# A change to a kernel

A Trainium2 kernel in raw Bass. Each change is traced through the code before it is run; then its result is given, and at the end why.

## The inputs

From the reference program:

~~~python
kernel_name = 'mk_adaln_d1_jaxref_r8_bc00a9'
~~~

The reference program's inputs, by name, type and shape:

~~~text
L0_attn_hidden_states: float32 [8, 512, 128]
L0_attn_Wq: float32 [128, 128]
L0_attn_bq: float32 [128]
L0_attn_Wk: float32 [128, 128]
L0_attn_bk: float32 [128]
L0_attn_Wv: float32 [128, 128]
L0_attn_bv: float32 [128]
L0_attn_Wo: float32 [128, 128]
L0_attn_bo: float32 [128]
L0_attn_rel_emb: float32 [257, 8]
L0_attn_M: float32 [16, 8, 8]
L0_attn_z: float32 [16, 8]
L0_attn_gate_alpha: float32 []
L0_ffn_gate_w: float32 [32, 128]
L0_ffn_gate_bias: float32 [32]
L0_ffn_w_gate: float32 [32, 64, 128]
L0_ffn_w_up: float32 [32, 64, 128]
L0_ffn_w_down: float32 [32, 128, 64]
L0_ffn_sh_gate: float32 [128, 128]
L0_ffn_sh_up: float32 [128, 128]
L0_ffn_sh_down: float32 [128, 128]
L0_c: float32 [8, 128]
L0_wmod: float32 [128, 768]
~~~

## The kernel

This version passes the check below. Parts that the changes do not touch are left out, as marked.

~~~python
from contextlib import ExitStack
import numpy as np
import concourse.bass as bass
from concourse import mybir
F32 = mybir.dt.float32
BF16 = mybir.dt.bfloat16
F32R = mybir.dt.float32r
ALU = mybir.AluOpType
ACT = mybir.ActivationFunctionType
AX_X = mybir.AxisListType.X
P = 128
B, S, D = 8, 512, 128
H, HD = 16, 8
HP = H // 2
KB = S // P
QG = 32
NG = S // QG
# ... lines 18 to 22 left out
E, I, G = 32, 64, 8
TOPG, TOPK = 4, 8
BLK = E * I // P
# ... lines 26 to 38 stand in the diff
    ctx = ExitStack()
    with ctx:
        def sb(name, shape, dt=F32):
            return ctx.enter_context(nc.sbuf_tensor(name, shape, dt))
        def sem(name):
            return ctx.enter_context(nc.semaphore(name))
        ident = sb("ident", [P, P])
        identb = sb("identb", [P, P], BF16)
        wq, wk, wv, wo = (sb(n, [P, D]) for n in ("wq", "wk", "wv", "wo"))
# ... lines 48 to 61 left out
        w_router = sb("w_router", [P, E])
        b_router = sb("b_router", [P, E])
        wg_hi, wg_lo, wu_hi, wu_lo = (
            sb(n, [P, BLK + 1, P], F32R) for n in ("wg_hi", "wg_lo", "wu_hi", "wu_lo"))
        wd = sb("wd", [P, BLK + 1, P])
# ... lines 67 to 72 stand in the diff
        rstd = sb("rstd", [P, KB])
# ... lines 74 to 76 left out
        q_pc, k_pc, far_pc = (sb(n, [P, 3, S], BF16) for n in ("q_pc", "k_pc", "far_pc"))
# ... lines 78 to 84 stand in the diff
        content_op = sb("content_op", [P, 2, S], BF16)
        rel_op = sb("rel_op", [P, 2, S], BF16)
        copied = sb("copied", [P, NCOPY, KB, S], BF16)
        key_max = sb("key_max", [P, NCOPY, S], BF16)
        col_max = sb("col_max", [P, KB, NG], BF16)
        max_rows = sb("max_rows", [KB * NG, P], BF16)
# ... lines 91 to 94 left out
        qrel = sb("qrel", [P, H, S], BF16)
# ... lines 96 to 116 stand in the diff
        top1, top2 = sb("top1", [P, KB * G]), sb("top2", [P, KB * G])
# ... lines 118 to 130 left out
        combine_pc = sb("combine_pc", [P, KB, 3, E], BF16)
# ... lines 132 to 140 left out
        ps = ctx.enter_context(nc.psum_tensor("ps", [P, 8, 512], F32))
        bank = [ps[:, n, :] for n in range(8)]
# ... lines 143 to 153 left out
        x_in, var_done, rstd_done, h_done, h_turned, h_t_done = (
            sem(n) for n in ("x_in", "var_done", "rstd_done", "h_done", "h_turned", "h_t_done"))
# ... lines 156 to 160 left out
        neg_part_done, neg_exp_done, sigma_done, linear_mm, linear_halves = (
            sem(n) for n in ("neg_part_done", "neg_exp_done", "sigma_done", "linear_mm", "linear_halves"))
        prep_chain, out_chain = sem("prep_chain"), sem("out_chain")
        operands_a, scores_a, scores_copied, half_maxima, key_maxima = (
            sem(n) for n in ("operands_a", "scores_a", "scores_copied", "half_maxima", "key_maxima"))
        max_turned, group_maxima, col_max_turned, max_rows_done, max_in = (
            sem(n) for n in ("max_turned", "group_maxima", "col_max_turned", "max_rows_done", "max_in"))
        handed_over, scores_b, exps, pv_done = (sem(n) for n in ("handed_over", "scores_b", "exps", "pv_done"))
        res_in, ctx_copied_a, ctx_copied_v, ctx_turned = (
            sem(n) for n in ("res_in", "ctx_copied_a", "ctx_copied_v", "ctx_turned"))
        comb_done, comb_turned, comb_t_done, attn_mm, attn_t_done, attn_turned, residual_done = (
            sem(n) for n in ("comb_done", "comb_turned", "comb_t_done", "attn_mm", "attn_t_done", "attn_turned",
                             "residual_done"))
        var2_done, rstd2_done, h2_done, h2_turned, h2_t_done, h2_split = (
            sem(n) for n in ("var2_done", "rstd2_done", "h2_done", "h2_turned", "h2_t_done", "h2_split"))
        logits_done, sigmoid_done, combine_done, combine_turned, combine_t_done = (
            sem(n) for n in ("logits_done", "sigmoid_done", "combine_done", "combine_turned", "combine_t_done"))
# ... lines 178 to 183 stand in the diff
                   max_stored]
# ... lines 185 to 198 left out
        RUNS = [(0, 3, 0, 0), (3, 2, 1, 0), (5, 1, 2, 0)]
# ... lines 200 to 217 stand in the diff
        block = ctx.enter_context(nc.Block())
        @block.sync
        def _(sp):
            def load(pairs, done):
                for dst, src in pairs:
                    sp.dma_start(dst, src).then_inc(done, 16)
            def load_x(b):
                sp.dma_start(x_pre[:], a["x"][bass.ds(b, 1)].rearrange("o (n p) d -> p (o n) d", p=P)
                             ).then_inc(x_in, 16)
            def load_for_output(b):
                sp.wait_ge(pv_done, ONE + NU * (b + 1))
                sp.nop(nofuse=True)
                sp.dma_start(x_res, a["x"][bass.ds(b, 1)].rearrange("o (n p) d -> p (o n) d", p=P)).then_inc(res_in, 16)
# ... lines 231 to 249 left out
            def load_stacks(b):
                sp.wait_ge(pieces_stored, ONE + 16 * N_STORES * (b + 1))
                sp.nop(nofuse=True)
                sp.wait_ge(scores_b, ONE + KB * NG * b)
                for s in range(2):
                    for r, (pq, _) in enumerate(PIECES):
                        rows = slice(SLOT * s + HD * r, SLOT * s + HD * (r + 1))
                        sp.dma_start(qst[rows, :, s, :], q_dram[0, pq].rearrange("(d a s) q -> s d a q", d=HD, s=2)[s]
                                     ).then_inc(stacks_in, 16)
                    for r, n, pq, pk in RUNS:
                        rows = slice(SLOT * s + HD * r, SLOT * s + HD * (r + n))
                        for dst, keys in ((kst, k_dram[0]), (kst_far, k_dram[1])):
                            sp.dma_start(dst[rows], keys[pk:pk + n].rearrange("r (d a s) q -> s (r d) a q", d=HD, s=2)[s]
                                         ).then_inc(stacks_in, 16)
                        sp.dma_start(qrel[rows].rearrange("p h q -> p (h q)"),
                                     q_dram[1 + s, pq].rearrange("(d h) q -> d (h q)", d=HD).unsqueeze(0).broadcast_to(
                                         [n, HD, H * S])).then_inc(stacks_in, 16)
            def load_maxima(b):
                sp.wait_ge(max_in, ONE + 32 * b)
                sp.nop(nofuse=True)
                sp.wait_ge(max_rows_done, b + 1)
                for a2 in range(2):
                    for s in range(2):
                        sp.dma_start(max_dram[s].rearrange("(c a) g q -> a c g q", a=2)[a2],
                                     max_rows[:, (2 * a2 + s) * QG:(2 * a2 + s + 1) * QG]).then_inc(max_stored, 16)
                sp.wait_ge(max_stored, ONE + 64 * (b + 1))
                sp.nop(nofuse=True)
                for s in range(2):
                    sp.dma_start(qst[SLOT * s + MROW:SLOT * s + MROW + 1, :, s, :],
                                 max_dram[s:s + 1].rearrange("s a g q -> s a (g q)")).then_inc(max_in, 16)
# ... lines 280 to 286 stand in the diff
            load(table_loads, tables_in)
            load(expert_loads, experts_in)
            store_pieces(0)
            sp.wait_ge(pool_set, POOL_SETS)
# ... lines 291 to 306 stand in the diff
        def _(pool):
# ... lines 308 to 361 left out
        def _(act):
# ... lines 363 to 374 left out
            def bias_k(b):
                act.wait_ge(far_pieces_done, ONE + b)
                act.wait_ge(k_mm, b + 1)
                act.activation(k_t[:], bank[3], ACT.Identity, bias=bk[:]).then_inc(k_biased, 1)
            def copy_lead(b):
                act.wait_ge(q_pieces_done, b + 1)
                act.wait_ge(lead_stored, ONE + 16 * b)
                act.copy(q_lead[:], q_pc[:, 0, :].rearrange("p (j i) -> p i j", i=H)).then_inc(lead_copied, 1)
# ... lines 383 to 394 stand in the diff
                    if n % UNIT == 0:
                        act.wait_ge(pv_done, ONE + NU * b + max(u - 1, 0))
                    act.wait_ge(scores_b, ONE + KB * NG * b + n + 1)
                    q0 = QG * (g % UNIT)
                    act.activation(probs[:, u % 2, :, q0:q0 + QG], bank[n % NT].rearrange("p (h q) -> p h q", q=QG),
                                   ACT.Exp, scale=SCORE_SCALE).then_inc(exps, 1)
                    if prepare_next and n == TURN_H:
                        turned_h(b + 1)
                    if prepare_next and n == MM_Q:
                        bias_q(b + 1)
                    if prepare_next and n == MM_K:
                        bias_k(b + 1)
# ... lines 407 to 465 stand in the diff
            dve.wait_ge(vec_set, 1)
# ... lines 467 to 483 left out
            def cut_table():
                const_link(dve.tensor_copy(rel_piece, rel32))
                const_link(dve.tensor_scalar(rel[:], rel_piece, piece_mask[:, 0:1], None, ALU.mult))
                for piece in (1, 2):
# ... lines 488 to 490 left out
                    ins = dve.scalar_tensor_tensor(rel[:], rel_piece, piece_mask[:, piece:piece + 1], rel[:],
# ... lines 492 to 513 left out
                def link(ins):
                    nonlocal count
                    count += 1
                    ins.then_inc(prep_chain, 1)
                    dve.wait_ge(prep_chain, PREP_LINKS * b + count)
# ... lines 519 to 532 left out
                def split(src, pc, done):
                    link(dve.tensor_copy(pc[:, 0, :], src[:]))
                    link(dve.tensor_tensor(rest[:], src[:], pc[:, 0, :], ALU.subtract))
                    link(dve.tensor_copy(pc[:, 1, :], rest[:]))
                    dve.tensor_tensor(pc[:, 2, :], rest[:], pc[:, 1, :], ALU.subtract).then_inc(done, 1)
# ... lines 538 to 582 left out
            def group_halves(b, g):
# ... lines 584 to 586 left out
                if g >= NCOPY:
                    dve.wait_ge(max_turned, NG * b + g - NCOPY + 1)
                dve.wait_ge(half_maxima, NG * b + g + 1)
                dve.tensor_tensor(key_max[:, g % NCOPY, :], half[:, 0, :], half[:, 1, :], ALU.max).then_inc(key_maxima, 1)
            def group_reduce(b, g):
# ... lines 592 to 605 stand in the diff
                    count += 1
                    ins.then_inc(out_chain, 1)
                    dve.wait_ge(out_chain, OUT_LINKS * b + count)
                def combine_heads():
# ... lines 610 to 613 left out
                    link(dve.tensor_tensor(comb.rearrange("p n (h d) -> p (n h) d", d=HD), local[:, :, 0:HD],
                                           den_inv[:].unsqueeze(2).broadcast_to([P, KB * H, HD]), ALU.mult))
# ... lines 616 to 624 stand in the diff
                    dve.wait_ge(sigmoid_done, b + 1)
                    link(dve.tensor_tensor(biased[:], score[:], b_router[:].unsqueeze(1).broadcast_to([P, KB, E]),
# ... lines 627 to 659 left out
                def weigh_experts():
# ... lines 661 to 667 left out
                    link(dve.tensor_copy(combine_pc[:, :, 0, :], combine[:]))
                    link(dve.tensor_tensor(combine_rest[:], combine[:], combine_pc[:, :, 0, :], ALU.subtract))
# ... lines 670 to 688 stand in the diff
                    if maxima_next and h == DVE_AT["hand"]:
                        hand_over(b + 1)
                    if h == DVE_AT["residual"]:
                        residual()
                        variance(link, x1, var2_done)
# ... lines 694 to 732 stand in the diff
            hand_over(0)
            for k in range(1, NG + LAG):
                if k <= NG:
                    group_halves(0, k - 1)
                if k >= LAG:
# ... lines 738 to 747 stand in the diff
            for m in range(6):
                last = pe.matmul(ps[:, 0, B * m:B * (m + 1)], wmod[:, D * m:D * (m + 1)], silu_c, start=True, stop=True)
            last.then_inc(mod_mm, 1)
            def turn(dst, src, identity):
                for n in range(KB):
                    last = pe.transpose(dst(n), src(n), identity)
# ... lines 754 to 761 stand in the diff
                pe.matmul(bank[3], w[:], h_t[:], start=True, stop=True).then_inc(done, 1)
            def project_v(b):
                pe.wait_ge(k_biased, b + 1)
                for n in range(KB):
                    last = pe.matmul(cut(bank[3], n), cut(h_t, n), wv[:], start=True, stop=True)
                last.then_inc(v_mm, 1)
            def linear_half(b, half):
# ... lines 769 to 772 left out
                else:
                    pe.wait_ge(linear_halves, ONE + 2 * b + 1)
                for n in range(2):
# ... lines 776 to 788 stand in the diff
                    last = pe.matmul(dst, cut(keys[:, 0, :], kb), content_op[:, g % 2, :], start=True,
                                     stop=not near(kb, g), skip_group_check=True)
                    for u in range(2 if near(kb, g) else 0):
                        t0 = P * kb - (QG * g + H * u) + S - 1
                        last = pe.matmul(dst.rearrange("p (h q) -> p h q", q=QG)[:, :, H * u:H * (u + 1)],
                                         rel_lead[:, t0:t0 + P], rel_op[:, g % 2, 256 * u:256 * (u + 1)],
# ... lines 795 to 811 stand in the diff
                dst = bank[n % NT]
                if n >= NT:
                    pe.wait_ge(exps, ONE + KB * NG * b + n - NT + 1)
                keys = kst if near(kb, g) else kst_far
                for hp in range(HP):
                    last = pe.matmul(dst[:, 2 * QG * hp:2 * QG * (hp + 1)], cut(keys[:, hp, :], kb),
# ... lines 818 to 820 left out
                for j in range(0, QG if near(kb, g) else 0, 2):
                    q0 = QG * g + j
                    t0 = P * kb - q0 + S - 1
# ... lines 824 to 836 stand in the diff
                        last = pe.matmul(ps[32 * j:32 * (j + 1), 4 + c, QU * half:QU * (half + 1)],
                                         v_ones[:, kb, 4 * c + j, :], probs[:, u % 2, 4 * c + j, :],
                                         start=(u == 0), stop=(kb == KB - 1), tile_position=(0, 32 * j),
# ... lines 840 to 855 stand in the diff
                        project(b + 1, wk, q_biased, k_mm)
                    if prepare_next and n == MM_V:
                        project_v(b + 1)
                    if prepare_next and n == MM_LIN0:
# ... lines 860 to 879 stand in the diff
                        pe.wait_ge(ctx_copied_v, 2 * b + 2)
                        for n in range(KB):
                            for c in range(4):
                                last = pe.transpose(cut(bank[4 + n], c), cut(ctx_t[:, c, :], n), ident[:])
# ... lines 884 to 943 stand in the diff
# ... lines 944 to 948 left out
# ... lines 949 to 955 stand in the diff
            pe.wait_ge(consts_ready, 4)
# ... lines 957 to 967 stand in the diff
    by_dim = lambda w: np.asarray(w).reshape(H, HD, -1).transpose(1, 0, 2).reshape(D, -1)
# ... lines 969 to 986 left out
    down = np.asarray(v["L0_ffn_w_down"]).transpose(0, 2, 1).reshape(BLK, P, D)
    down = np.concatenate([down, t(v["L0_ffn_sh_down"])[None]], 0).transpose(1, 0, 2)
# ... lines 989 to 1003 left out
        "sel": np.tile(np.eye(E, dtype=f), (3, 1)),
# ... lines 1005 to 1019 left out
~~~

## The check

Each version is built for the chip and then run in the instruction-level simulator with its race detector on. The run must end, and the outputs must be finite and agree with the reference within bounds. A version can fail by a data race, a semaphore race, a deadlock, NaN or inf, wrong values, a read of memory that it has not written, or a refusal by the build. The simulator fills memory that was never written with NaN and refuses most reads of bytes that still belong to an earlier tile.

## Change 1, to the kernel above

~~~diff
--- before.py
+++ after.py
@@ -26,13 +26,15 @@
 BIG = 3.0e38
 SCORE_SCALE = float(1.0 / np.sqrt(np.float32(HD)))
 NT = 3
+NLEAD = 2
+TURN_BANK, TAIL_BANK = 2, 3
 UNIT = 8
 NU = KB * NG // UNIT
 QU = QG * UNIT
-NGATED = 6
+NGATED = 2
 NCOPY = 2
 ONE = 1
-PREP_LINKS, OUT_LINKS = 18, 27
+PREP_LINKS, OUT_LINKS = 18, 26
 def near(kb, g):
     return abs(kb - g * QG // P) <= 1
 def build(nc, a, out):
@@ -67,6 +69,7 @@
         sel32 = sb("sel32", [3 * E, E])
         sel = sb("sel", [3 * E, E, I], BF16)
         x_pre = sb("x_pre", [P, KB, D])
+        v_new = x_pre
         mod_pre = sb("mod_pre", [P, 2])
         stats = sb("stats", [P, KB, 6])
         mean_var = sb("mean_var", [P, KB, 2])
@@ -78,7 +81,6 @@
         q_even, q_odd = sb("q_even", [P, 3, S], BF16), sb("q_odd", [P, 3, S], BF16)
         q_lead = sb("q_lead", [P, H, 2 * NG], BF16)
         sigma = sb("sigma", [P, S])
-        v_new = sb("v_new", [P, KB, D])
         linear_new = sb("linear_new", [P, KB, D])
         linear_den = sb("linear_den", [P, KB, H])
         lead = sb("lead", [P, H, 2 * NG], BF16)
@@ -96,21 +98,21 @@
         probs = sb("probs", [P, 2, H, QU])
         spare = probs[:].rearrange("p a h q -> p (a h q)")
         ctx_t = spare[:, 0:4 * S].rearrange("p (a q) -> p a q", a=4)
+        comb_t, attn_t, h2_t = ctx_t[:, 0, :], ctx_t[:, 1, :], ctx_t[:, 3, :]
+        h2_nat = spare[:, 2 * S:3 * S].rearrange("p (n d) -> p n d", d=D)
         comb = spare[:, 4 * S:5 * S].rearrange("p (n d) -> p n d", d=D)
-        comb_t = spare[:, 5 * S:6 * S]
-        gated = spare[:, 0:NGATED * S].rearrange("p (a q) -> p a q", a=NGATED)
-        silu_g = spare[:, 6 * S:8 * S].rearrange("p (a q) -> p a q", a=2)
+        x_res = spare[:, 5 * S:6 * S].rearrange("p (n d) -> p n d", d=D)
+        gated = spare[:, 6 * S:8 * S].rearrange("p (a q) -> p a q", a=NGATED)
+        silu_g = spare[:, 8 * S:10 * S].rearrange("p (a q) -> p a q", a=2)
         inner = spare[:, 10 * S:12 * S].rearrange("p (a q) -> p a q", a=2)
-        attn_t, y_t = spare[:, 8 * S:9 * S], spare[:, 9 * S:10 * S]
-        h2_nat = spare[:, 12 * S:13 * S].rearrange("p (n d) -> p n d", d=D)
-        h2_t = spare[:, 13 * S:14 * S]
-        x_res = spare[:, 14 * S:15 * S].rearrange("p (n d) -> p n d", d=D)
-        combine_t = spare[0:3 * E, 15 * S:15 * S + S // 2].bitcast(BF16)
+        y_t = spare[:, 12 * S:13 * S]
         h2_hi, h2_lo = sb("h2_hi", [P, S], F32R), sb("h2_lo", [P, S], F32R)
         mod_post = sb("mod_post", [P, 5])
         linear = sb("linear", [P, KB, D])
         den_inv = sb("den_inv", [P, KB * H])
-        x1 = sb("x1", [P, KB, D])
+        x1, x_keep = sb("x1", [P, KB, D]), sb("x_keep", [P, KB, D])
+        mod_y = sb("mod_y", [P, 1])
+        combine_t = sb("combine_t", [3 * E, S], BF16)
         score = sb("score", [P, KB, E])
         biased = sb("biased", [P, KB, E])
         pair_hi, pair_lo = sb("pair_hi", [P, KB * G, 2]), sb("pair_lo", [P, KB * G, 2])
@@ -178,6 +180,7 @@
         gate_mm, up_mm, spread_mm, silu_done, gated_done, inner_done, down_mm = (
             sem(n) for n in ("gate_mm", "up_mm", "spread_mm", "silu_done", "gated_done", "inner_done", "down_mm"))
         y_t_done, y_turned, x2_done, stored = (sem(n) for n in ("y_t_done", "y_turned", "x2_done", "stored"))
+        kept, h2_rounded = sem("kept"), sem("h2_rounded")
         carried = [h_done, x2_done, q_copies_done, stacks_in, operands_a, scores_b, pieces_stored, scores_a,
                    col_max_turned, max_in, exps, pv_done, comb_done, sigma_done, h_turned, far_pieces_done,
                    stored, linear_halves, linear_mm, handed_over, lead_copied, lead_stored,
@@ -200,18 +203,12 @@
         N_STACK = 2 * (len(PIECES) + 3 * len(RUNS))
         N_MAX = 2
         TURN_H, MM_Q, MM_K, MM_V, EXP_NEG, MM_LIN0, MM_LIN1 = 18, 21, 26, 34, 37, 42, 48
-        PE_AT = dict(context=2, comb=6, attn=8, attn_turn=10, h2=15, route=18, weights=25)
-        ACT_AT = dict(comb=6, attn=8, h2=15, route=18, weights=26)
-        DVE_AT = dict(comb=4, hand=8, residual=10, norm=13, split=17, rank=19, choose=19, weigh=23)
-        GATES, WEIGHTS = 9, 12
-        SECOND_NORM = 7
-        SLOTS = GATES + BLK + 2
-        weighted_at = {k: [] for k in range(SLOTS)}
-        for n in range(BLK + 1):
-            k = max(WEIGHTS, GATES + n + 1)
-            while len(weighted_at[k]) == 2:
-                k += 1
-            weighted_at[k].append(n)
+        PE_AT = dict(context=1, comb=4, attn=5, attn_turn=7, h2=13, route=16)
+        ACT_AT = dict(comb=4, attn=5, h2=13, route=16)
+        DVE_AT = dict(comb=1, hand=3, residual=8, norm=10, rank=17, choose=20, weigh=23)
+        FIRST_BLOCK = 1
+        SECOND_NORM = 4
+        SLOTS = FIRST_BLOCK + BLK + 2
         VALUES = (1, 3, 5, 7)
         POOL_SETS, VEC_SETS = 6, 4
         LAG = 2
@@ -280,7 +277,7 @@
             def store_out(b):
                 sp.wait_ge(x2_done, ONE + b + 1)
                 sp.nop(nofuse=True)
-                sp.dma_start(out[bass.ds(b, 1)].rearrange("o (n p) d -> p (o n) d", p=P), x1[:]).then_inc(stored, 16)
+                sp.dma_start(out[bass.ds(b, 1)].rearrange("o (n p) d -> p (o n) d", p=P), x_keep[:]).then_inc(stored, 16)
             load(mod_loads, mod_in)
             load_x(0)
             load(first_loads, first_in)
@@ -291,16 +288,20 @@
             sp.wait_ge(vec_set, VEC_SETS)
             load_stacks(0)
             load_maxima(0)
-            with sp.Fori(0, B - 1) as t:
-                sp.wait_ge(h_turned, ONE + t + 1)
+            def one_batch(b):
+                sp.wait_ge(handed_over, ONE + 2 * b + 1)
                 sp.nop(nofuse=True)
-                load_x(t + 1)
-                store_pieces(t + 1)
-                load_for_output(t)
-                load_stacks(t + 1)
-                load_maxima(t + 1)
-                store_out(t)
+                load_x(b + 1)
+                store_pieces(b + 1)
+                load_for_output(b)
+                load_stacks(b + 1)
+                load_maxima(b + 1)
+            one_batch(0)
+            with sp.Fori(1, B - 1) as t:
+                one_batch(t)
+                store_out(t - 1)
             load_for_output(B - 1)
+            store_out(B - 2)
             store_out(B - 1)
             sp.wait_ge(stored, ONE + 16 * B)
         @block.gpsimd
@@ -383,12 +384,12 @@
             def exp_negative(b):
                 act.wait_ge(neg_part_done, b + 1)
                 act.activation(sigma[:], sigma[:], ACT.Exp).then_inc(neg_exp_done, 1)
-            def copy_scores(b, g):
-                if g >= NCOPY:
+            def copy_scores(b, g, tiles):
+                if g >= NCOPY and 0 in tiles:
                     act.wait_ge(key_maxima, NG * b + g - NCOPY + 1)
-                for kb in range(KB):
+                for kb in tiles:
                     act.wait_ge(scores_a, ONE + KB * NG * b + KB * g + kb + 1)
-                    act.copy(copied[:, g % NCOPY, kb, :], bank[(KB * g + kb) % NT]).then_inc(scores_copied, 1)
+                    act.copy(copied[:, g % NCOPY, kb, :], bank[(KB * g + kb) % NLEAD]).then_inc(scores_copied, 1)
             def attend(b, prepare_next):
                 for n in range(KB * NG):
                     kb, g, u = n // NG, n % NG, n // UNIT
@@ -407,59 +408,74 @@
                         copy_lead(b + 1)
                     if prepare_next and n == EXP_NEG:
                         exp_negative(b + 1)
-            def after_attend(b, maxima_next):
+            def gate_block(f, n):
+                act.wait_ge(gate_mm, (BLK + 1) * f + n + 1)
+                if n >= 2:
+                    act.wait_ge(gated_done, (BLK + 1) * f + n - 1)
+                act.activation(silu_g[:, n % 2, :], bank[4], ACT.Silu).then_inc(silu_done, 1)
+            def scale_output(f):
+                act.wait_ge(kept, 2 * f + 1)
+                act.wait_ge(down_mm, (BLK + 1) * (f + 1))
+                act.activation(y_t, bank[7], ACT.Identity, scale=mod_y[:, 0:1]).then_inc(y_t_done, 1)
+            def after_attend(b, feed, maxima_next):
                 act.wait_ge(pv_done, ONE + NU * (b + 1))
                 for c in range(2):
                     act.copy(ctx_t[:, c, :], bank[4 + c]).then_inc(ctx_copied_a, 1)
                 def steps(h):
                     if h == ACT_AT["comb"]:
                         act.wait_ge(comb_turned, b + 1)
-                        act.copy(comb_t, bank[4]).then_inc(comb_t_done, 1)
+                        act.copy(comb_t, bank[TAIL_BANK]).then_inc(comb_t_done, 1)
                     if h == ACT_AT["attn"]:
                         act.wait_ge(attn_mm, b + 1)
-                        act.activation(attn_t, bank[5], ACT.Identity, bias=mod_post[:, 4:5],
+                        act.activation(attn_t, bank[TAIL_BANK], ACT.Identity, bias=mod_post[:, 4:5],
                                        scale=mod_post[:, 0:1]).then_inc(attn_t_done, 1)
                     if h == ACT_AT["h2"]:
                         act.wait_ge(h2_turned, b + 1)
-                        act.activation(h2_t, bank[6], ACT.Identity, bias=mod_post[:, 1:2],
+                        act.activation(h2_t, bank[TAIL_BANK], ACT.Identity, bias=mod_post[:, 1:2],
                                        scale=mod_post[:, 2:3]).then_inc(h2_t_done, 1)
                     if h == ACT_AT["route"]:
                         act.wait_ge(logits_done, b + 1)
-                        act.activation(score[:], ps[:, 7, 0:KB * E].rearrange("p (n e) -> p n e", e=E),
+                        act.activation(score[:], ps[:, TAIL_BANK, 0:KB * E].rearrange("p (n e) -> p n e", e=E),
                                        ACT.Sigmoid).then_inc(sigmoid_done, 1)
-                    if h == ACT_AT["weights"]:
-                        act.wait_ge(combine_turned, b + 1)
-                        act.copy(combine_t, bank[6].bitcast(BF16)[0:3 * E, 0:S]).then_inc(combine_t_done, 1)
                 for k in range(SLOTS):
-                    steps(2 * k)
+                    n = k - FIRST_BLOCK
+                    steps(3 * k)
                     if maxima_next and k < NG:
-                        copy_scores(b + 1, k)
-                    steps(2 * k + 1)
-                    if GATES <= k <= GATES + BLK:
-                        n = k - GATES
-                        act.wait_ge(gate_mm, (BLK + 1) * b + n + 1)
-                        if n >= 2:
-                            act.wait_ge(gated_done, (BLK + 1) * b + n - 1)
-                        act.activation(silu_g[:, n % 2, :], bank[4], ACT.Silu).then_inc(silu_done, 1)
-                act.wait_ge(down_mm, (BLK + 1) * (b + 1))
-                act.activation(y_t, bank[7], ACT.Identity, scale=mod_post[:, 3:4]).then_inc(y_t_done, 1)
+                        copy_scores(b + 1, k, (0, 1))
+                    steps(3 * k + 1)
+                    if feed and 0 <= n <= BLK:
+                        gate_block(b - 1, n)
+                    if maxima_next and k < NG:
+                        copy_scores(b + 1, k, (2, 3))
+                    steps(3 * k + 2)
+                if feed:
+                    scale_output(b - 1)
+                act.wait_ge(combine_turned, b + 1)
+                act.copy(combine_t[:], bank[TAIL_BANK].bitcast(BF16)[0:3 * E, 0:S]).then_inc(combine_t_done, 1)
+            def feed_last(f):
+                for n in range(BLK + 1):
+                    gate_block(f, n)
+                scale_output(f)
             turned_h(0)
             bias_q(0)
             bias_k(0)
             copy_lead(0)
             exp_negative(0)
             for g in range(NG):
-                copy_scores(0, g)
+                copy_scores(0, g, range(KB))
             act.wait_ge(experts_in, 16 * len(expert_loads))
             act.copy(wg_hi[:], wg32).then_inc(experts_hi, 1)
             act.copy(wu_hi[:], wu32).then_inc(experts_hi, 1)
             act.wait_ge(tables_in, 16 * len(table_loads))
             act.copy(sel[:], sel32[:].unsqueeze(2).broadcast_to([3 * E, E, I])).then_inc(consts_ready, 1)
-            with act.Fori(0, B - 1) as t:
+            attend(0, True)
+            after_attend(0, False, True)
+            with act.Fori(1, B - 1) as t:
                 attend(t, True)
-                after_attend(t, True)
+                after_attend(t, True, True)
             attend(B - 1, False)
-            after_attend(B - 1, False)
+            after_attend(B - 1, True, False)
+            feed_last(B - 1)
         @block.vector
         def _(dve):
             dve.memset(v_ones[:], 0.0).then_inc(vec_set, 1)
@@ -592,14 +608,43 @@
                 if g == 0:
                     dve.wait_ge(col_max_turned, ONE + b)
                 dve.wait_ge(max_turned, NG * b + g + 1)
-                dve.tensor_reduce(col_max[:, :, g], bank[3].bitcast(BF16)[:, 0:KB * P].rearrange(
+                dve.tensor_reduce(col_max[:, :, g], bank[TURN_BANK].bitcast(BF16)[:, 0:KB * P].rearrange(
                     "p (c k) -> p c k", k=P), AX_X, ALU.max).then_inc(group_maxima, 1)
             def negate_maxima(b):
                 dve.wait_ge(max_stored, ONE + 64 * b)
                 dve.wait_ge(col_max_turned, ONE + b + 1)
-                dve.tensor_scalar(max_rows[:], bank[3].bitcast(BF16)[0:KB * NG, 0:P], -1.0, None,
+                dve.tensor_scalar(max_rows[:], bank[TURN_BANK].bitcast(BF16)[0:KB * NG, 0:P], -1.0, None,
                                   ALU.mult).then_inc(max_rows_done, 1)
-            def after_attend(b, maxima_next):
+            def gate_block(f, n):
+                e = (BLK + 1) * f + n
+                dve.wait_ge(silu_done, e + 1)
+                dve.wait_ge(up_mm, e + 1)
+                dve.tensor_tensor(gated[:, n % NGATED, :], bank[5], silu_g[:, n % 2, :],
+                                  ALU.mult).then_inc(gated_done, 1)
+            def weigh_block(f, n):
+                if n >= 2:
+                    dve.wait_ge(down_mm, (BLK + 1) * f + n - 1)
+                dve.wait_ge(gated_done, (BLK + 1) * f + n + 1)
+                dve.wait_ge(spread_mm, BLK * f + n + 1)
+                dve.tensor_tensor(inner[:, n % 2, :], bank[6], gated[:, n % NGATED, :],
+                                  ALU.mult).then_inc(inner_done, 1)
+            def add_output(f):
+                dve.wait_ge(kept, 2 * f + 2)
+                dve.wait_ge(y_turned, f + 1)
+                dve.tensor_tensor(x_keep[:], bank[6].rearrange("p (n d) -> p n d", d=D), x_keep[:],
+                                  ALU.add).then_inc(x2_done, 1)
+            def split(b, feed):
+                dve.wait_ge(h2_t_done, b + 1)
+                if feed:
+                    dve.wait_ge(up_mm, (BLK + 1) * b)
+                dve.tensor_copy(h2_hi[:], h2_t).then_inc(h2_rounded, 1)
+                dve.wait_ge(h2_rounded, b + 1)
+                dve.tensor_tensor(h2_lo[:], h2_t, h2_hi[:], ALU.subtract).then_inc(h2_split, 1)
+            def keep(f):
+                dve.wait_ge(stored, ONE + 16 * f)
+                dve.tensor_copy(mod_y[:], mod_post[:, 3:4]).then_inc(kept, 1)
+                dve.tensor_copy(x_keep[:], x1[:]).then_inc(kept, 1)
+            def after_attend(b, feed, maxima_next):
                 count = 0
                 def link(ins):
                     nonlocal count
@@ -616,9 +661,8 @@
                     dve.tensor_tensor(comb, comb, linear[:], ALU.add).then_inc(comb_done, 1)
                 def residual():
                     dve.wait_ge(res_in, 16 * (b + 1))
-                    dve.wait_ge(stored, ONE + 16 * b)
                     dve.wait_ge(attn_turned, b + 1)
-                    dve.tensor_tensor(x1[:], bank[5].rearrange("p (n d) -> p n d", d=D), x_res,
+                    dve.tensor_tensor(x1[:], bank[TAIL_BANK].rearrange("p (n d) -> p n d", d=D), x_res,
                                       ALU.add).then_inc(residual_done, 1)
                     dve.wait_ge(residual_done, b + 1)
                 def rank_groups():
@@ -670,19 +714,6 @@
                     link(dve.tensor_copy(combine_pc[:, :, 1, :], combine_rest[:]))
                     dve.tensor_tensor(combine_pc[:, :, 2, :], combine_rest[:], combine_pc[:, :, 1, :],
                                       ALU.subtract).then_inc(combine_done, 1)
-                def gate_block(n):
-                    e = (BLK + 1) * b + n
-                    dve.wait_ge(silu_done, e + 1)
-                    dve.wait_ge(up_mm, e + 1)
-                    dve.tensor_tensor(gated[:, n % NGATED, :], bank[5], silu_g[:, n % 2, :],
-                                      ALU.mult).then_inc(gated_done, 1)
-                def weigh_block(n):
-                    if n >= 2:
-                        dve.wait_ge(down_mm, (BLK + 1) * b + n - 1)
-                    dve.wait_ge(gated_done, (BLK + 1) * b + n + 1)
-                    dve.wait_ge(spread_mm, BLK * b + n + 1)
-                    dve.tensor_tensor(inner[:, n % 2, :], bank[6], gated[:, n % NGATED, :],
-                                      ALU.mult).then_inc(inner_done, 1)
                 def steps(h):
                     if h == DVE_AT["comb"]:
                         combine_heads()
@@ -694,39 +725,44 @@
                     if h == DVE_AT["norm"]:
                         dve.wait_ge(rstd2_done, b + 1)
                         normalise(x1, h2_nat, h2_done)
-                    if h == DVE_AT["split"]:
-                        dve.wait_ge(h2_t_done, b + 1)
-                        link(dve.tensor_copy(h2_hi[:], h2_t))
-                        dve.tensor_tensor(h2_lo[:], h2_t, h2_hi[:], ALU.subtract).then_inc(h2_split, 1)
                     if h == DVE_AT["rank"]:
                         rank_groups()
                     if h == DVE_AT["choose"]:
                         choose_experts()
                     if h == DVE_AT["weigh"]:
                         weigh_experts()
+                if feed:
+                    dve.wait_ge(kept, 2 * b)
                 batch_columns(mod_post, 2, 5, b)
                 dve.wait_ge(pv_done, ONE + NU * (b + 1))
                 for c in range(2, 4):
                     dve.tensor_copy(ctx_t[:, c, :], bank[4 + c]).then_inc(ctx_copied_v, 1)
                 for k in range(SLOTS):
-                    steps(2 * k)
+                    n = k - FIRST_BLOCK
+                    steps(3 * k)
                     if maxima_next and 1 <= k <= NG:
                         group_halves(b + 1, k - 1)
-                    steps(2 * k + 1)
+                    steps(3 * k + 1)
                     if maxima_next and LAG <= k < NG + LAG:
                         group_reduce(b + 1, k - LAG)
                     if maxima_next and k == NG + LAG:
                         negate_maxima(b + 1)
-                    if GATES <= k <= GATES + BLK:
-                        gate_block(k - GATES)
-                    for n in weighted_at[k]:
-                        if n < BLK:
-                            weigh_block(n)
-                dve.wait_ge(y_turned, b + 1)
-                dve.tensor_tensor(x1[:], bank[6].rearrange("p (n d) -> p n d", d=D), x1[:],
-                                  ALU.add).then_inc(x2_done, 1)
+                    if feed and 0 <= n <= BLK:
+                        gate_block(b - 1, n)
+                    steps(3 * k + 2)
+                    if feed and 0 <= n < BLK:
+                        weigh_block(b - 1, n)
+                split(b, feed)
+                if feed:
+                    add_output(b - 1)
                 if count != OUT_LINKS:
                     raise ValueError(f"OUT_LINKS is {count}")
+            def feed_last(f):
+                for n in range(BLK + 1):
+                    gate_block(f, n)
+                    if n < BLK:
+                        weigh_block(f, n)
+                add_output(f)
             prepare(0, first=True)
             dve.wait_ge(tables_in, 16 * len(table_loads))
             dve.tensor_copy(rel_lead[:], rel_lead32).then_inc(rel_lead_ready, 1)
@@ -738,10 +774,16 @@
                     group_reduce(0, k - LAG)
             negate_maxima(0)
             cut_table()
-            with dve.Fori(0, B - 1) as t:
+            prepare(1)
+            after_attend(0, False, True)
+            with dve.Fori(1, B - 1) as t:
+                keep(t - 1)
                 prepare(t + 1)
-                after_attend(t, True)
-            after_attend(B - 1, False)
+                after_attend(t, True, True)
+            keep(B - 2)
+            after_attend(B - 1, True, False)
+            keep(B - 1)
+            feed_last(B - 1)
         @block.tensor
         def _(pe):
             pe.wait_ge(silu_c_done, 1)
@@ -754,8 +796,11 @@
                 return last
             def cut(tile, n):
                 return tile[:, P * n:P * (n + 1)]
-            def turn_h(b):
+            def turn_h(b, after=None):
                 pe.wait_ge(h_done, ONE + b + 1)
+                if after is not None:
+                    pe.nop(nofuse=True)
+                    pe.wait_ge(combine_t_done, after)
                 turn(lambda n: cut(bank[3], n), lambda n: x_pre[:, n, :], ident[:]).then_inc(h_turned, 1)
             def project(b, w, before, done):
                 pe.wait_ge(before, b + 1)
@@ -776,13 +821,14 @@
                     last = pe.matmul(ps[:, 3, (D + H) * n:(D + H) * (n + 1)], cut(sigma, 2 * half + n), mz[:],
                                      start=True, stop=True)
                 last.then_inc(linear_mm, 1)
-            def lead_scores(b, g):
-                pe.wait_ge(operands_a, ONE + 2 * NG * b + 2 * g + 2)
-                for kb in range(KB):
+            def lead_scores(b, g, tiles):
+                if 0 in tiles:
+                    pe.wait_ge(operands_a, ONE + 2 * NG * b + 2 * g + 2)
+                for kb in tiles:
                     n = KB * g + kb
-                    dst = bank[n % NT]
-                    if n >= NT:
-                        pe.wait_ge(scores_copied, KB * NG * b + n - NT + 1)
+                    dst = bank[n % NLEAD]
+                    if n >= NLEAD:
+                        pe.wait_ge(scores_copied, KB * NG * b + n - NLEAD + 1)
                     else:
                         pe.wait_ge(exps, ONE + KB * NG * b)
                     keys = k_pc if near(kb, g) else far_pc
@@ -795,17 +841,15 @@
                                          start=False, stop=(u == 1), skip_group_check=True)
                     last.then_inc(scores_a, 1)
             def turn_maxima(b, g):
-                if g == 0:
-                    pe.wait_ge(linear_halves, ONE + 2 * (b + 1))
-                else:
+                if g > 0:
                     pe.wait_ge(group_maxima, NG * b + g)
                 pe.wait_ge(key_maxima, NG * b + g + 1)
-                turn(lambda c: cut(bank[3].bitcast(BF16), c), lambda c: cut(key_max[:, g % NCOPY, :], c),
+                turn(lambda c: cut(bank[TURN_BANK].bitcast(BF16), c), lambda c: cut(key_max[:, g % NCOPY, :], c),
                      identb[:]).then_inc(max_turned, 1)
             def turn_col_max(b):
                 pe.wait_ge(group_maxima, NG * (b + 1))
                 pe.nop(nofuse=True)
-                pe.transpose(bank[3].bitcast(BF16)[0:KB * NG, 0:P], col_max[:].rearrange("p c g -> p (c g)"),
+                pe.transpose(bank[TURN_BANK].bitcast(BF16)[0:KB * NG, 0:P], col_max[:].rearrange("p c g -> p (c g)"),
                              identb[:]).then_inc(col_max_turned, 1)
             def full_scores(b, n):
                 kb, g = n // NG, n % NG
@@ -824,13 +868,14 @@
                     last = pe.matmul(by_query[:, :, j:j + 2], rel[:, t0:t0 + P], qrel[:, :, q0:q0 + 2],
                                      start=False, stop=(j == QG - 2), skip_group_check=True)
                 last.then_inc(scores_b, 1)
-            def values(b, u, quarters):
+            def values(b, u, quarters, fed):
                 kb, half = u // 2, u % 2
                 if u == 0 and 0 in quarters:
                     pe.wait_ge(handed_over, ONE + 2 * b + 2)
                     pe.nop(nofuse=True)
-                    pe.wait_ge(x2_done, ONE + b)
-                    pe.nop(nofuse=True)
+                    if fed is not None:
+                        pe.wait_ge(x2_done, ONE + fed)
+                        pe.nop(nofuse=True)
                 pe.wait_ge(exps, ONE + KB * NG * b + UNIT * (u + 1))
                 for c in quarters:
                     for j in range(4):
@@ -840,16 +885,16 @@
                                          skip_group_check=True)
                 if 3 in quarters:
                     last.then_inc(pv_done, 1)
-            def attend(b, prepare_next):
+            def attend(b, prepare_next, fed=None):
                 pe.wait_ge(stacks_in, ONE + 16 * N_STACK * (b + 1))
                 pe.nop(nofuse=True)
                 pe.wait_ge(max_in, ONE + 16 * N_MAX * (b + 1))
                 for n in range(KB * NG):
                     full_scores(b, n)
                     if n >= UNIT and n % UNIT in VALUES:
-                        values(b, n // UNIT - 1, [VALUES.index(n % UNIT)])
+                        values(b, n // UNIT - 1, [VALUES.index(n % UNIT)], fed)
                     if prepare_next and n == TURN_H:
-                        turn_h(b + 1)
+                        turn_h(b + 1, None if fed is None else b)
                     if prepare_next and n == MM_Q:
                         project(b + 1, wq, h_t_done, q_mm)
                     if prepare_next and n == MM_K:
@@ -860,20 +905,40 @@
                         linear_half(b + 1, 0)
                     if prepare_next and n == MM_LIN1:
                         linear_half(b + 1, 1)
-                values(b, NU - 1, range(4))
-            def after_attend(b, maxima_next):
-                def two_part_product(dst, w_hi, w_lo):
-                    pe.matmul(dst, w_lo, h2_hi[:], start=True, stop=False)
-                    pe.matmul(dst, w_hi, h2_lo[:], start=False, stop=False)
-                    return pe.matmul(dst, w_hi, h2_hi[:], start=False, stop=True)
-                def down(n):
-                    if n < BLK:
-                        pe.wait_ge(inner_done, BLK * b + n + 1)
-                        src = inner[:, n % 2, :]
-                    else:
-                        pe.wait_ge(gated_done, (BLK + 1) * (b + 1))
-                        src = gated[:, n % NGATED, :]
-                    pe.matmul(bank[7], wd[:, n, :], src, start=(n == 0), stop=(n == BLK - 1)).then_inc(down_mm, 1)
+                values(b, NU - 1, range(4), fed)
+            def two_part_product(dst, w_hi, w_lo):
+                pe.matmul(dst, w_lo, h2_hi[:], start=True, stop=False)
+                pe.matmul(dst, w_hi, h2_lo[:], start=False, stop=False)
+                return pe.matmul(dst, w_hi, h2_hi[:], start=False, stop=True)
+            def gate_block(f, n):
+                if n >= 1:
+                    pe.wait_ge(silu_done, (BLK + 1) * f + n)
+                else:
+                    pe.wait_ge(h2_split, f + 1)
+                two_part_product(bank[4], wg_hi[:, n, :], wg_lo[:, n, :]).then_inc(gate_mm, 1)
+            def up_block(f, n):
+                if n >= 1:
+                    pe.wait_ge(gated_done, (BLK + 1) * f + n)
+                two_part_product(bank[5], wu_hi[:, n, :], wu_lo[:, n, :]).then_inc(up_mm, 1)
+            def spread_block(f, n):
+                if n == 0:
+                    pe.wait_ge(combine_t_done, f + 1)
+                else:
+                    pe.wait_ge(inner_done, BLK * f + n)
+                pe.matmul(bank[6], sel[:, 2 * n:2 * n + 2, :].rearrange("p e i -> p (e i)"), combine_t[:],
+                          start=True, stop=True).then_inc(spread_mm, 1)
+            def down_block(f, n):
+                if n < BLK:
+                    pe.wait_ge(inner_done, BLK * f + n + 1)
+                    src = inner[:, n % 2, :]
+                else:
+                    pe.wait_ge(gated_done, (BLK + 1) * (f + 1))
+                    src = gated[:, n % NGATED, :]
+                pe.matmul(bank[7], wd[:, n, :], src, start=(n == 0), stop=(n == BLK)).then_inc(down_mm, 1)
+            def turn_output(f):
+                pe.wait_ge(y_t_done, f + 1)
+                turn(lambda n: cut(bank[6], n), lambda n: cut(y_t, n), ident[:]).then_inc(y_turned, 1)
+            def after_attend(b, feed, maxima_next):
                 def steps(h):
                     if h == PE_AT["context"]:
                         pe.wait_ge(ctx_copied_a, 2 * b + 2)
@@ -884,60 +949,66 @@
                         last.then_inc(ctx_turned, 1)
                     if h == PE_AT["comb"]:
                         pe.wait_ge(comb_done, ONE + b + 1)
-                        turn(lambda n: cut(bank[4], n), lambda n: comb[:, n, :], ident[:]).then_inc(comb_turned, 1)
+                        turn(lambda n: cut(bank[TAIL_BANK], n), lambda n: comb[:, n, :], ident[:]).then_inc(comb_turned, 1)
                     if h == PE_AT["attn"]:
                         pe.wait_ge(comb_t_done, b + 1)
-                        pe.matmul(bank[5], wo[:], comb_t, start=True, stop=True).then_inc(attn_mm, 1)
+                        pe.matmul(bank[TAIL_BANK], wo[:], comb_t, start=True, stop=True).then_inc(attn_mm, 1)
                     if h == PE_AT["attn_turn"]:
                         pe.wait_ge(attn_t_done, b + 1)
-                        turn(lambda n: cut(bank[5], n), lambda n: cut(attn_t, n), ident[:]).then_inc(attn_turned, 1)
+                        turn(lambda n: cut(bank[TAIL_BANK], n), lambda n: cut(attn_t, n), ident[:]).then_inc(attn_turned, 1)
                     if h == PE_AT["h2"]:
                         pe.wait_ge(h2_done, b + 1)
-                        turn(lambda n: cut(bank[6], n), lambda n: h2_nat[:, n, :], ident[:]).then_inc(h2_turned, 1)
+                        turn(lambda n: cut(bank[TAIL_BANK], n), lambda n: h2_nat[:, n, :], ident[:]).then_inc(h2_turned, 1)
                     if h == PE_AT["route"]:
                         pe.wait_ge(h2_t_done, b + 1)
                         for n in range(KB):
-                            last = pe.matmul(ps[:, 7, E * n:E * (n + 1)], cut(h2_t, n), w_router[:],
+                            last = pe.matmul(ps[:, TAIL_BANK, E * n:E * (n + 1)], cut(h2_t, n), w_router[:],
                                              start=True, stop=True)
                         last.then_inc(logits_done, 1)
-                    if h == PE_AT["weights"]:
-                        pe.wait_ge(combine_done, b + 1)
-                        turn(lambda n: bank[6].bitcast(BF16)[0:3 * E, P * n:P * (n + 1)],
-                             lambda n: combine_pc[:, n, :, :].rearrange("p s e -> p (s e)"),
-                             identb[:]).then_inc(combine_turned, 1)
                 for k in range(SLOTS):
-                    steps(2 * k)
+                    n = k - FIRST_BLOCK
+                    steps(3 * k)
                     if maxima_next and k < NG:
-                        lead_scores(b + 1, k)
-                    steps(2 * k + 1)
+                        lead_scores(b + 1, k, (0, 1))
+                    steps(3 * k + 1)
+                    if feed and 0 <= n <= BLK:
+                        gate_block(b - 1, n)
+                    if maxima_next and k < NG:
+                        lead_scores(b + 1, k, (2,))
+                    if feed and 0 <= n <= BLK:
+                        up_block(b - 1, n)
+                    if maxima_next and k < NG:
+                        lead_scores(b + 1, k, (3,))
+                    steps(3 * k + 2)
+                    if feed and 0 <= n < BLK:
+                        spread_block(b - 1, n)
+                    if feed and 1 <= n <= BLK:
+                        down_block(b - 1, n - 1)
                     if maxima_next and LAG <= k < NG + LAG:
                         turn_maxima(b + 1, k - LAG)
                     if maxima_next and k == NG + LAG:
                         turn_col_max(b + 1)
-                    if GATES <= k <= GATES + BLK:
-                        n = k - GATES
-                        if n >= 1:
-                            pe.wait_ge(silu_done, (BLK + 1) * b + n)
-                        else:
-                            pe.wait_ge(h2_split, b + 1)
-                        two_part_product(bank[4], wg_hi[:, n, :], wg_lo[:, n, :]).then_inc(gate_mm, 1)
-                        if n >= 1:
-                            pe.wait_ge(gated_done, (BLK + 1) * b + n)
-                        two_part_product(bank[5], wu_hi[:, n, :], wu_lo[:, n, :]).then_inc(up_mm, 1)
-                    for n in weighted_at[k]:
-                        if n < BLK:
-                            if n == 0:
-                                pe.wait_ge(combine_t_done, b + 1)
-                            else:
-                                pe.wait_ge(inner_done, BLK * b + n)
-                            pe.matmul(bank[6], sel[:, 2 * n:2 * n + 2, :].rearrange("p e i -> p (e i)"), combine_t,
-                                      start=True, stop=True).then_inc(spread_mm, 1)
-                        if 1 <= n < BLK:
-                            down(n - 1)
-                down(BLK)
-                down(BLK - 1)
-                pe.wait_ge(y_t_done, b + 1)
-                turn(lambda n: cut(bank[6], n), lambda n: cut(y_t, n), ident[:]).then_inc(y_turned, 1)
+                if feed:
+                    down_block(b - 1, BLK)
+                pe.wait_ge(combine_done, b + 1)
+                turn(lambda n: bank[TAIL_BANK].bitcast(BF16)[0:3 * E, P * n:P * (n + 1)],
+                     lambda n: combine_pc[:, n, :, :].rearrange("p s e -> p (s e)"),
+                     identb[:]).then_inc(combine_turned, 1)
+                if feed:
+                    turn_output(b - 1)
+                pe.wait_ge(h2_split, b + 1)
+            def feed_last(f):
+                pe.wait_ge(x2_done, ONE + f)
+                pe.nop(nofuse=True)
+                for n in range(BLK + 1):
+                    gate_block(f, n)
+                    up_block(f, n)
+                    if n < BLK:
+                        spread_block(f, n)
+                    if n >= 1:
+                        down_block(f, n - 1)
+                down_block(f, BLK)
+                turn_output(f)
             pe.wait_ge(first_in, 16 * len(first_loads))
             turn_h(0)
             project(0, wq, h_t_done, q_mm)
@@ -949,7 +1020,7 @@
             pe.wait_ge(rel_lead_ready, 1)
             for k in range(NG + LAG):
                 if k < NG:
-                    lead_scores(0, k)
+                    lead_scores(0, k, range(KB))
                 if k >= LAG:
                     turn_maxima(0, k - LAG)
             turn_col_max(0)
@@ -957,11 +1028,14 @@
             pe.wait_ge(vec_set, VEC_SETS)
             pe.wait_ge(tables_in, 16 * len(table_loads))
             pe.wait_ge(experts_in, 16 * len(expert_loads))
-            with pe.Fori(0, B - 1) as t:
-                attend(t, True)
-                after_attend(t, True)
-            attend(B - 1, False)
-            after_attend(B - 1, False)
+            attend(0, True)
+            after_attend(0, False, True)
+            with pe.Fori(1, B - 1) as t:
+                attend(t, True, t - 1)
+                after_attend(t, True, True)
+            attend(B - 1, False, B - 2)
+            after_attend(B - 1, True, False)
+            feed_last(B - 1)
 def _layouts(v):
     f = np.float32
     t = lambda w: np.ascontiguousarray(np.asarray(w).T)
~~~

### Trace

1. Hunks in order.
- Constants: `NLEAD = 2`, `TURN_BANK, TAIL_BANK = 2, 3`, `NGATED` 6 to 2, `OUT_LINKS` 27 to 26.
- `v_new = x_pre`. Most `probs` overlays move (`comb_t`, `attn_t`, `h2_t`, `h2_nat`, `x_res`, `gated`, `silu_g`, `y_t`). New: `x_keep`, `mod_y`, `combine_t`; new semaphores `kept`, `h2_rounded`.
- Slots: three steps per k, `SLOTS` = 1+16+2 = 19.
- SP: `load_x` waits on `handed_over`; stores lag one batch and read `x_keep`.
- ACT, DVE, PE: the experts of b-1 run inside `after_attend(b)`; `feed_last` drains batch 7. Lead scores use banks 0 and 1, maxima turns bank 2, the tail chain bank 3.

2. Overlays. `probs` is 2·16·256 = 8192 floats = 16S. Used: ctx 0-4S, comb 4S, x_res 5S, gated 6-8S, silu 8-10S, inner 10-12S, y_t 12S. Inside ctx: comb_t 0, attn_t 1, h2_nat 2, h2_t 3. Is a ctx column overwritten before PE transposes it? comb_t is written after `comb_turned`, h2_nat after the residual and h2_t after `h2_turned`, all later than `ctx_turned`. No clash.

3. Could the next exp overwrite live overlays? The exp waits on `scores_b`, so on PE. Before `attend(b+1)` PE has issued `turn_output` and passed `pe.wait_ge(h2_split, b + 1)`. The skill's TensorE page says matmuls complete in program order, so the y_t, gated and inner reads are over. The h2_t read by DVE is covered by `h2_split`. x_res was read earlier on DVE, before `residual_done`.

4. Banks 4-7: does the first fed block hit heads still being read? PE context is h=1 (k=0). At k=1, `steps(4)` waits `comb_done, ONE + b + 1`, and only then does `gate_block(b-1, 0)` write bank 4. DVE has consumed the heads by then, so banks 5, 6 and 7 are free too.

5. Values of batch b write banks 4-7 after `x2_done >= ONE + fed`. For b=1, fed=0: value 1, already there, and nothing was fed in batch 0. For b=2, fed=1: value 2, raised by `add_output(0)`. For b=7, fed=6: value 7, from `add_output(5)`. That is the last bank 6 reader each time. `feed_last(7)` waits for 8, from `add_output(6)`. Bank 7 was read by `scale_output` before `y_t_done`.

6. Bank 3. Tail chain: comb turn, ACT copy, `comb_t_done`, attn matmul, ACT, `attn_t_done`, turn, DVE residual, `h2_done`, turn, ACT, `h2_t_done`, router, sigmoid, `combine_done`, turn, ACT copy. Every rewrite follows its reader's semaphore. Next, `turn_h(b+1)` waits `combine_t_done >= b`; for b=1 that is 1, raised in `after_attend(0)`. For b=0 no tail has run. Start of the tail: the linear halves were read in `prepare(b+1)`, ahead of `comb_done` on DVE as far as the printed order tells; those lines are left out.

7. Bank 2: the removed `linear_halves` wait belonged to bank 3. `turn_maxima(b+1, 0)` follows the lead score that waits for all exps of b, so the third score bank is read out. `full_scores(b+1, 2)` follows `max_in`, which follows `max_rows_done`, the last reader. Banks 0 and 1: each tile from n=2 on waits `scores_copied` n-2+1, matching two slots. The last copies are covered by the maxima chain.

8. Counts inside the experts. gated slot n%2: DVE writes n after its own weigh n-2, known complete through the `gated_done` wait in weigh n-1. silu slot: `gated_done >= n-1`. inner slot: `down_mm >= n-1`. Down order is 0..15, then 16 with gated[0]; `stop=(n == BLK)` now matches the last. In n=0 of a new f, gated[0] was read by PE in down 16, before the new `up_mm`. In `feed_last`, silu n=0 waits on a gate matmul that follows `x2_done`. All hold.

9. Deadlock, slot k=2 with feed. PE: tiles 0,1; attn_turn; gate 1 (silu 1); tile 2; up 1 (gated 1); tile 3; spread 1 (inner 1); down 0; turn_maxima(0) (key_maxima 1). Every need came from DVE or ACT at k=1. DVE then reduces 0, gates 1, adds the residual at h=8, weighs 1. k=3: DVE norm at h=10 needs rstd2, from unprinted code placed by `SECOND_NORM` 4; PE there needs `gated_done` 2, given at k=2. The old offset (norm at k=6, number 7) is the same distance. k=17: gate 16, down 15, turn_maxima(15); k=18: column maxima and negation. ACT: rank input h=16 precedes DVE h=17. No cycle found.

10. `kept`. `keep(f)` waits `stored >= ONE + 16f`. f=0: 1, preset. f=1: SP has `store_out(0)` at the end of t=1. f=7: `store_out(6)` after the loop, its x2_done being 8. `after_attend(b)` waits `kept >= 2b` before `batch_columns` and the new x1, so both copies are done. `scale_output` waits 2f+1, the mod_y copy, first of two ordered DVE increments; `add_output` waits 2f+2.

11. `split`: h2_hi rewritten after `up_mm >= 17b`, the last reader of batch b-1. `h2_rounded >= b+1` orders the same-engine read. One link went, and 27-1 = 26. combine_t is rewritten after `combine_turned`, behind all spreads on PE.

12. `v_new = x_pre`. Does anything still need the old x_pre when v is written? v comes after `v_mm`, which follows the h turn. When may x(b+1) land? SP waits `handed_over >= ONE + 2b + 1`, the first of batch b's two increments (values wait for +2). This is safe if the first one marks the v copy. The body of `hand_over` is left out, so it stays open, though nothing printed contradicts it. Hand-over runs in the previous batch, so no cycle arises.

13. Space: v_new frees 2 KiB, x_keep adds 2 KiB, combine_t 1 KiB, mod_y 4 bytes. Growth is small, and the total cannot be formed. Operands: the combine_t copy goes from PSUM to bf16 SBUF on ACT, as before. Waits with register values start at 1 or more, since the fed loop begins at 1.

14. Weighing: no printed line gives a fault. The riskiest access is the DMA into `x_pre` against the last read of `v_new`, closed by `sp.wait_ge(handed_over, ONE + 2 * b + 1)` if the v copy increments first; failing that, a data race would be met first. The expected result is a pass.

Verdict before the run: it passes the check (chance of passing: 77 in 100).

### Result

The version passed the check. It also gave the right result on a Trainium2 chip.

## Why change 1 passed

A near version failed with a data race:

~~~text
PsumBankConflict: PSUM bank conflict (core 0): DVE READ(ps) and the earlier PE WRITE(ps) both use PSUM bank 6, partitions 0-31, and nothing orders them: the earlier instruction is PE instruction #13306 and engine DVE is only synchronized with PE instructions through #13299.
Prior Instruction I-9780 :  PE Matmult wait:S[combine_t_done]>=8 out=[dt.float32@ps_set+3072:[[4096, 128], [1, 512]]] in=[dt.bfloat16@combine_t_set:[[512, 96], [1, 512]], dt.bfloat16@sel_set:[[2048, 96], [1, 128]]] start_tensor_calc=True stop_tensor_calc=True tile_size=(128, 128) tile_position=(0, 0)  update:S[spread_mm]++1
[cut]
~~~

From that version to this one:

~~~diff
--- before.py
+++ after.py
@@ -999,4 +999,6 @@
                 pe.wait_ge(h2_split, b + 1)
             def feed_last(f):
+                pe.wait_ge(x2_done, ONE + f)
+                pe.nop(nofuse=True)
                 for n in range(BLK + 1):
                     gate_block(f, n)
~~~

The place most easily broken is bank 6 on entry to `feed_last(7)`. There DVE's `add_output(6)` reads `bank[6]`, and PE's `spread_block(7, 0)` writes it next.

On DVE, `split(b, feed)` is issued before `add_output(b - 1)`. `h2_split` at 8 therefore says nothing about that add. The other wait before the spread, `pe.wait_ge(combine_t_done, f + 1)`, is raised by ACT's copy out of bank 3. Neither covers the read of bank 6.

In this version `pe.wait_ge(x2_done, ONE + f)` waits for 1 + 7 = 8. That is the preset 1 plus `add_output` of batches 0 to 6, so the read is over. Inside the fed batches the same job is done in `values` by `pe.wait_ge(x2_done, ONE + fed)`. The last batch has no later `values` call, so it needs its own wait.

The near version lacks exactly these two lines. Its message names bank 6, a DVE read, and the PE matmul with `wait:S[combine_t_done]>=8` and `update:S[spread_mm]++1`, which is `spread_block(7, 0)`. The message does not print the reader's instruction; `add_output(6)` is the likely one.

The PSUM page of the Trainium skill gives the rule: two engines on one bank and quadrant must be ordered.

The trace in hindsight. The forecast was right, and step 5 decided it: "`feed_last(7)` waits for 8, from `add_output(6)`" is the order whose absence failed the near version. Step 14 ranked `x_pre` as riskiest instead.

Step 9 is false where it lists tile 2 and tile 3 and says "Every need came from DVE or ACT at k=1". With two banks, tile 2 needs the copy of tile 0 of the same group, and tile 3 that of tile 1, both made by ACT at k=2. ACT issues `copy_scores(b + 1, k, (0, 1))` before its gate block, so no cycle follows.

Steps 6, 9 and 12 rested on left-out lines, the linear reads, the second norm and `hand_over`. The passing run found no race or deadlock there.

To carry over. When work is deferred to a later batch and drained once after the loop, check that the drain has its own wait for the last reader of each PSUM bank it rewrites, since the wait in the loop's next trip does not run for it.
